# A change to a kernel

A Trainium2 kernel in raw Bass. Each change is traced through the code before it is run; then its result is given, and at the end why.

## The inputs

From the reference program:

~~~python
kernel_name = 'mk_sandwich_d1_jaxref_r4_a9de32'
_drawn_inputs = setup_inputs
def setup_inputs(seed: int=0):
    np.random.seed(seed)
    _w = jnp.asarray
    def _L0_attn_setup():
        import jax, jax.numpy as jnp
        import numpy as np
        B, S, D, H = (2, 512, 512, 16)
        HD = D // H
        SCALE = 1.0 / np.sqrt(D).astype(np.float32)
        key = jax.random.key(seed)
        k1, k2, k3 = jax.random.split(key, 3)
        x = jax.random.normal(k1, (B, S, D), dtype=jnp.float32)
        W_qkv = jax.random.normal(k2, (3 * D, D), dtype=jnp.float32) * (1.0 / np.sqrt(D))
        W_proj = jax.random.normal(k3, (D, D), dtype=jnp.float32) * (1.0 / np.sqrt(D))
        return {'x': x, 'W_qkv': W_qkv, 'W_proj': W_proj}
    _L0_attn_in = _L0_attn_setup()
    def _L0_ffn_setup():
        import jax, jax.numpy as jnp
        import numpy as np
        B, S, D = (2, 512, 512)
        MOE_D = 352
        E = 16
        K = 6
        ALPHA = 0.001
        def _moe_forward(x, gate_w, w_gate, w_up, w_down):
            b, s, d = x.shape
            T = b * s
            h = x.reshape(T, d)
            logits = h @ gate_w.T
            scores = jax.nn.softmax(logits.astype(jnp.float32), axis=-1)
            topk_w, topk_idx = jax.lax.top_k(scores, K)
            cw = jnp.zeros((T, E), jnp.float32)
            cw = cw.at[jnp.arange(T)[:, None], topk_idx].add(topk_w)
            y = jnp.zeros((T, d), x.dtype)
            for e in range(E):
                g = h @ w_gate[e].T
                u = h @ w_up[e].T
                out = jax.nn.silu(g) * u @ w_down[e].T
                y = y + cw[:, e:e + 1].astype(x.dtype) * out
            counts = jnp.sum(jax.nn.one_hot(topk_idx.reshape(b, s * K), E, dtype=jnp.float32), axis=1)
            ce = counts * (E / (s * K))
            scores_bse = scores.reshape(b, s, E)
            aux = jnp.mean(jnp.sum(ce * scores_bse.mean(axis=1), axis=1)) * ALPHA
            return (y.reshape(b, s, d), aux)
        key = jax.random.key(seed)
        ks = jax.random.split(key, 5)
        sd = 1.0 / np.sqrt(D)
        sm = 1.0 / np.sqrt(MOE_D)
        return {'x': jax.random.normal(ks[0], (B, S, D), jnp.float32), 'gate_w': jax.random.normal(ks[1], (E, D), jnp.float32) * sd, 'w_gate': jax.random.normal(ks[2], (E, MOE_D, D), jnp.float32) * sd, 'w_up': jax.random.normal(ks[3], (E, MOE_D, D), jnp.float32) * sd, 'w_down': jax.random.normal(ks[4], (E, D, MOE_D), jnp.float32) * sm}
    _L0_ffn_in = _L0_ffn_setup()
    _d = {'L0_attn_x': _L0_attn_in['x'], 'L0_attn_W_qkv': _L0_attn_in['W_qkv'], 'L0_attn_W_proj': _L0_attn_in['W_proj'], 'L0_ffn_gate_w': _L0_ffn_in['gate_w'], 'L0_ffn_w_gate': _L0_ffn_in['w_gate'], 'L0_ffn_w_up': _L0_ffn_in['w_up'], 'L0_ffn_w_down': _L0_ffn_in['w_down']}
    _x0 = _d['L0_attn_x']
    _d['L0_attn_x'] = jax.random.normal(jax.random.fold_in(jax.random.key(seed), 1), (1, 2048, 512), dtype=_x0.dtype)
    del _x0
    return _d
def setup_inputs(seed=0):
    import zlib
    import numpy as np
    out = dict(_drawn_inputs(seed))
    spreads = {}
    factors = {}
    for name, (base, spread) in spreads.items():
        noise = np.random.default_rng([zlib.crc32(name.encode()), seed]).standard_normal(out[name].shape)
        drawn = base * np.exp(spread * noise) if base else spread * noise
        out[name] = jnp.asarray(drawn.astype(out[name].dtype))
    for name, factor in factors.items():
        out[name] = (out[name] * factor).astype(out[name].dtype)
    return out
~~~

## The kernel

This version passes the check below. Parts that the changes do not touch are left out, as marked.

~~~python
from contextlib import ExitStack
import numpy as np
import concourse.bass as bass
from concourse import mybir
F32 = mybir.dt.float32
F32R = mybir.dt.float32r
ALU = mybir.AluOpType
ACT = mybir.ActivationFunctionType
AX_X = mybir.AxisListType.X
P = 128
T, D, H = 2048, 512, 16
HD = D // H
E, F, TOPK = 16, 352, 6
KC = D // P
NT = T // P
NB = 512
NTB = T // NB
EPS = 1e-5
SCALE = float(1.0 / np.sqrt(D))
# ... lines 20 to 95 left out
def embed_qkv(nc, ctx, space, x_dram, wqkv_dram, rows, v_all, ident, ln_consts, qk_dram, multi, stack1, early_landed,
              head0_max_landed, parked, masks):
    sb = lambda n, s, d: space.enter_context(nc.sbuf_tensor(n, s, d))
    pb = lambda n, s: space.enter_context(nc.psum_tensor(n, s, F32))
# ... lines 100 to 439 left out
def attention(nc, ctx, rows, v_all, ident, qk_dram, multi, stack1, early_landed, head0_max_landed, parked, masks, flat, wproj_dram,
              wgate_dram, wproj_landed, units, spent):
    sb = lambda n, s, d: ctx.enter_context(nc.sbuf_tensor(n, s, d))
    pb = lambda n, s: ctx.enter_context(nc.psum_tensor(n, s, F32))
# ... lines 444 to 509 left out
        assert [s.num for s in spent] == list(range(spent[0].num, spent[0].num + len(spent)))
# ... lines 511 to 565 left out
    def act_part(act):
# ... lines 567 to 577 left out
        def head(h, p, visit, first, last):
            for t, (j, kp, c0) in enumerate(S_TILES):
# ... lines 580 to 587 left out
                nc.scalar.activation(prob[:, t % RING, :, c0:NB], sp_[:, t % 2, :, c0:NB], ACT.Exp,
                                     scale=SCALE).then_inc(prob_ready, 1)
# ... lines 590 to 662 left out
    def pe_part(pe):
# ... lines 664 to 710 left out
        def scores(h, p, t):
# ... lines 712 to 714 left out
            for b in range(2):
# ... lines 716 to 721 left out
                if diagonal:
                    mask = mask_k[:, :] if b and not skipped else mask_k[:, P:2 * P]
# ... lines 724 to 800 left out
F16 = mybir.dt.float16
SLOTS = T // P
FORCED = 3
STAGED = 2
TILES = (T * TOPK + E * (P - 1)) // P
QUADS = -(-(T * TOPK // P - FORCED - 3 * E) // 4)
DOUBLES = (TILES - 4 * QUADS - E - FORCED) // 2
SINGLES = TILES - 4 * QUADS - 2 * DOUBLES - FORCED
assert SINGLES >= E
KINDS = ((4, 0, QUADS), (2, QUADS, QUADS + DOUBLES), (1, QUADS + DOUBLES, QUADS + DOUBLES + SINGLES))
# ... lines 811 to 828 left out
STRIDE = SLOTS + 1
NO_SLOT = E * STRIDE
WINDOW = (E - TOPK + 1) * STRIDE
HCH = ((0, 128), (128, 128), (256, 96))
W_PARTS = tuple((c * 2 * F, (c + 1) * 2 * F) for c in range(KC)) + tuple((GU + c * D, GU + (c + 1) * D) for c in range(3))
GU_PARTS = KC
NP = len(W_PARTS)
CODE_BIT = 65536
KIND_AT = 32
# ... lines 838 to 841 left out
HOT_RING = 4
EDGES_POOL = (10, 13)
EDGE_ITEMS = [(s, k) for s in range(NT) if s not in EDGES_POOL for k in range(TOPK)]
# ... lines 845 to 858 left out
def split_plan():
    front, back = [{t: [] for t in range(TILES)} for _ in range(2)]
    for b in range(STAGED, BLOCKS):
        f, n, after_one = FIRST[b - 1], SIZE[b - 1], SIZE[b - 2] == 1
        for i in range(NP):
# ... lines 864 to 867 left out
            elif n == 1:
                (front[f] if 2 <= i < GU_PARTS else back[f + (1 if i >= GU_PARTS else -1)]).append((b, i))
            elif i < GU_PARTS:
# ... lines 871 to 875 left out
assert ([q for t in range(TILES) for q in FRONT_SPLITS[t] + BACK_SPLITS[t]] ==
        [(b, i) for b in range(STAGED, BLOCKS) for i in range(NP)])
def shared_space(ctx, nc, big, parts):
    with ExitStack() as inner:
        small = [inner.enter_context(nc.sbuf_tensor(*part)) for part in parts]
    return small, [ctx.enter_context(nc.sbuf_tensor(*one)) for one in big]
def layer_stage(nc, embed, attend, attended, x_dram, wproj_landed, w_dram, h_dram, acc_dram, list_dram, chosen_dram, out_dram, rows, flat, ident, ln_consts):
    with ExitStack() as ctx:
        sb = lambda n, s, d: ctx.enter_context(nc.sbuf_tensor(n, s, d))
        pb = lambda n, s: ctx.enter_context(nc.psum_tensor(n, s, F32))
        sem = lambda n: ctx.enter_context(nc.semaphore(n))
# ... lines 887 to 889 left out
        ((x_in, branch, cw, spare_id, token_iota,
          scratch, ones16, before16, lane_iota, edge_iota, zero16), (w_raw[1],)) = shared_space(ctx, nc, (("m_w_raw1", [P, WCOLS], F32),), (
              ("p_x_in", [P, 4, D], F32), ("p_branch", [P, 2, D], F32), ("r_cw", [P, NT, E], F32),
              ("c_spare_id", [P, 1], F32), ("c_token", [P, NT], F32),
              ("c_scratch", [P, P], F32), ("c_ones16", [P, P], F16), ("c_before16", [P, P], F16),
              ("c_lane", [P, P], F16), ("c_edge", [P, NO_SLOT], F16),
              ("c_zero16", [P, P], F16)))
        (p_at_hi, p_at_lo, zeros, turned_in, half, empty), (w_hi[1],) = shared_space(ctx, nc, (("m_w_hi1", [P, WCOLS], F32R),), (
            ("p_at_hi", [P, 2, KC, P], F32R), ("p_at_lo", [P, 2, KC, P], F32R), ("p_zeros", [P, HROW], F32),
            ("r_turned_in", [E, 4 * P], F32), ("r_half", [P, NO_SLOT], F32), ("r_empty", [P, NO_SLOT], F32)))
# ... lines 900 to 919 stand in the diff
            ("r_code", [P, NT, E], F32)))
        ids = sb("list_ids", [P, NO_SLOT + 4], I32)
        expert_of, column_of = sb("expert_of", [P, 1], I32), sb("column_of", [P, 1], I32)
        chosen_of = sb("chosen_of", [P, E], F32)
# ... lines 924 to 927 left out
        (ht,), (ht_hi, ht_lo) = shared_space(ctx, nc, (("m_ht_hi", [P, 2, KC, P], F32R), ("m_ht_lo", [P, 2, KC, P], F32R)), (
# ... lines 929 to 938 left out
        list_ps = pb("p_list_ps", [P, NB])
# ... lines 940 to 953 left out
        cw_ready, mask_ready, rank_ready, earlier_ready = sem("p_cw_ready"), sem("p_mask_ready"), sem("p_rank_ready"), sem("p_earlier_ready")
        code_ready, coded, listed = sem("p_code_ready"), sem("p_coded"), sem("p_listed")
        lane_done, edge_act, edge_dve, edge_pool = (sem(f"p_{n}") for n in ("lane_done", "edge_act", "edge_dve", "edge_pool"))
        halved, chosen_stored, chosen_landed = sem("p_halved"), sem("p_chosen_stored"), sem("p_chosen_landed")
# ... lines 958 to 964 stand in the diff
        ht_ready, ht_hi_done, ht_lo_done = sem("m_ht_ready"), sem("m_ht_hi_done"), sem("m_ht_lo_done")
        picked_done, share_done = sem("m_picked_done"), sem("m_share_done")
        g_ready, u_ready, gate_done, act_done = sem("m_g_ready"), sem("m_u_ready"), sem("m_gate_done"), sem("m_act_done")
        at_ready, at_hi_done, at_lo_done = sem("m_at_ready"), sem("m_at_hi_done"), sem("m_at_lo_done")
# ... lines 969 to 975 left out
        block = ctx.enter_context(nc.Block())
# ... lines 977 to 980 left out
        def splits_before(b):
            return (b - STAGED) * NP
        def first_in_block(t):
            return t == FIRST[BLOCK_OF[t]]
        def table_entry(table, b):
            at = next(KIND_AT * k + ENTRY[b] - lo for k, (n, lo, hi) in enumerate(KINDS) if lo <= ENTRY[b] < hi)
            return table[at:at + 1, 0:1]
        def window(k):
            return slice((TOPK - 1 - k) * STRIDE, (TOPK - 1 - k) * STRIDE + WINDOW)
        def row_id(t):
            b = BLOCK_OF[t]
            if b < FORCED:
                return ids[:, b * STRIDE:b * STRIDE + 1]
# ... lines 994 to 1009 left out
        def wait_summed(eng, t):
            if t in POOL_SUMS:
                eng.wait_ge(pool_summed, POOL_SUMS.index(t) + 1)
            else:
                eng.wait_ge(pe_summed, PE_SUMS.index(t) + 1)
# ... lines 1015 to 1017 left out
        def _(sp):
# ... lines 1019 to 1025 left out
            for t in range(LOGITS_IN[-1] + 3):
# ... lines 1027 to 1033 left out
                if t in ZERO_AT:
                    h = ZERO_AT.index(t)
# ... lines 1036 to 1038 left out
                    if h == 0:
                        sp.dma_start(h_dram[T:T + P, :], zeros[:]).then_inc(cleared, 16)
                        sp.wait_ge(wexp_lo_done, NP)
                        sp.dma_start(w_raw[0][:], w_dram[1]).then_inc(wexp_landed, 16)
                for b, (lo, hi) in enumerate(BATCHES):
# ... lines 1044 to 1047 left out
            def load_gate_up(b):
                e = sp.value_load(table_entry(expert_of, b), min_val=0, max_val=E - 1)
                sp.dma_start(raw_of(b)[:, 0:GU], w_dram[bass.ds(e, 1), :, 0:GU].rearrange("a p n -> (a p) n")
                             ).then_inc(gu_landed[b % 2], 16)
                return e
            def load_down(b, e):
                sp.dma_start(raw_of(b)[:, GU:WCOLS], w_dram[bass.ds(e, 1), :, GU:WCOLS].rearrange("a p n -> (a p) n")
                             ).then_inc(down_landed[b % 2], 16)
# ... lines 1056 to 1062 stand in the diff
            sp.wait_ge(h_landed[1], 16)
            for a, z, landed in ((0, GU, gu_landed), (GU, WCOLS, down_landed)):
                sp.dma_start(w_raw[1][:, a:z], w_dram[STAGED, :, a:z]).then_inc(landed[STAGED % 2], 16)
            sp.wait_ge(tables, TABLES)
            sp.wait_ge(ids_stored, 16)
            fetch_ids(FORCED)
            for kind, (size, lo, hi) in enumerate(KINDS):
                sp.dma_start(chosen_dram[lo:hi, :], chosen_of[KIND_AT * kind:KIND_AT * kind + hi - lo, :]).then_inc(chosen_stored, 16)
            for b in range(FORCED + 1, FORCED + AHEAD):
                fetch_ids(b)
            sp.wait_ge(chosen_stored, 16 * len(KINDS))
            sp.dma_start(chosen[:, 0:LISTED, :], chosen_dram.unsqueeze(0).to_broadcast([P, LISTED, E])).then_inc(chosen_landed, 16)
            sp.wait_ge(wexp_lo_done, 2 * NP)
            load_down(3, load_gate_up(3))
            for b in range(STAGED, BLOCKS):
                if b >= FORCED and b + AHEAD < BLOCKS:
                    done = b + AHEAD - ID_RING
                    if done >= FORCED:
# ... lines 1081 to 1083 left out
                if b + 2 < BLOCKS:
                    sp.wait_ge(w_lo_done, splits_before(b) + GU_PARTS)
                    e = load_gate_up(b + 2)
                    sp.wait_ge(w_lo_done, splits_before(b) + NP)
# ... lines 1088 to 1090 left out
            sp.dma_start(late[:], sum_rows(1, 8, NT - 1)).then_inc(folded[1], 16)
# ... lines 1092 to 1104 left out
        def _(pool):
# ... lines 1106 to 1112 left out
            def constants():
# ... lines 1114 to 1123 left out
                for kind, (size, lo, hi) in enumerate(KINDS):
                    pool.wait_ge(made, 10 + kind)
# ... lines 1126 to 1130 left out
                nc.gpsimd.memset(not_past[:], 0.0).then_inc(made, 1)
                nc.gpsimd.memset(first_row[:], 0.0).then_inc(made, 1)
                nc.gpsimd.memset(ends[:, :, 0:1], 0.0).then_inc(made, 1)
                nc.gpsimd.memset(chosen[:, LISTED:BLOCKS, :], 0.0).then_inc(made, 1)
                constant(earlier[:, 0, :], pattern=[[STRIDE, E]], base=1 - CODE_BIT // P)
                nc.gpsimd.iota(ids[:, NO_SLOT - 1:NO_SLOT + 4], pattern=[[0, 5]], base=T, channel_multiplier=1).then_inc(made, 1)
                pool.wait_ge(made, CONSTANTS - 2 - FORCED)
# ... lines 1138 to 1143 left out
            def inverse_deviation(t, which):
# ... lines 1145 to 1148 left out
                nc.gpsimd.tensor_tensor(p_veps[:, which], p_mv[:, which, j, 1:2], ln_consts[:, 0:1], ALU.add).then_inc(p_norm[which], 1)
                nc.gpsimd.tensor_scalar(p_minus[:, which], p_mv[:, which, j, 0:1], -1.0, None, ALU.mult).then_inc(p_norm[which], 1)
# ... lines 1151 to 1157 left out
            for t in range(NT + 1):
# ... lines 1159 to 1162 left out
                if t < NT:
                    pool.wait_ge(branch_ready, t + 1)
                    pool.wait_ge(x_landed[t % 4], 16 * (t // 4 + 1))
                    nc.gpsimd.tensor_tensor(rows[:, t, :], branch[:, t % 2, :], x_in[:, t % 4, :], ALU.add).then_inc(x1_ready, 1)
            for s in EDGES_POOL:
                pool.wait_ge(coded, BATCH_OF[s] + 1)
                pool.wait_ge(listed, s - HOT_RING + 1)
                for k in range(TOPK):
                    nc.gpsimd.tensor_scalar(edge_hot[:, s % HOT_RING, k, :], edge_iota[:, window(k)], codes[:, s, k:k + 1], 2.0,
                                            ALU.is_le, ALU.mult).then_inc(edge_pool, 1)
            def gather(t):
                b = BLOCK_OF[t]
                if b >= FORCED and first_in_block(t):
                    pool.wait_ge(ids_landed[b % ID_RING], 16 * ((b - FORCED) // ID_RING + 1))
# ... lines 1177 to 1203 left out
            def add_loaded(t):
                pool.wait_ge(acc_summed[LAST_LOAD_OF[t]], 16)
                nc.gpsimd.tensor_tensor(final_tile(t), final_tile(t), last_tiles(t, t + 1)[:, 0, :], ALU.add).then_inc(pool_summed, 1)
# ... lines 1207 to 1220 left out
        def _(act):
            def attention_high(t):
# ... lines 1223 to 1225 left out
                nc.scalar.activation(p_at_hi[:, t % 2].rearrange("p c q -> p (c q)"), at_ps2[:, t % 2, :],
                                     ACT.Copy).then_inc(p_at_hi_done, 1)
# ... lines 1228 to 1230 left out
            nc.scalar.activation(p_w_hi[:, 0], w_proj[:, 0, :], ACT.Copy).then_inc(p_w_hi_done, 1)
            attention_high(0)
            for c in range(1, KC):
                nc.scalar.activation(p_w_hi[:, c], w_proj[:, c, :], ACT.Copy).then_inc(p_w_hi_done, 1)
            last_output()
            def static_split(b, i):
                a, z = W_PARTS[i]
                act.wait_ge(wexp_landed, 16 * (b + 1))
                nc.scalar.activation(w_hi[b][:, a:z], w_raw[0][:, a:z], ACT.Copy).then_inc(wexp_hi_done, 1)
            edged = [0]
            def edges(count):
                for s, k in EDGE_ITEMS[edged[0]:edged[0] + count]:
                    if k == 0:
                        act.wait_ge(coded, BATCH_OF[s] + 1)
                        if s >= HOT_RING:
                            act.wait_ge(listed, s - HOT_RING + 1)
                    nc.scalar.activation(edge_hot[:, s % HOT_RING, k, :], edge_iota[:, window(k)], ACT.Sign,
                                         bias=codes[:, s, k:k + 1], scale=JUST_UNDER).then_inc(edge_act, 1)
                edged[0] += count
            def scaled_branch(s):
# ... lines 1251 to 1253 left out
                nc.scalar.activation(branch[:, s % 2, :], prj[:, s % 2, :], ACT.Identity, bias=p_shift[:, 0, s % 2],
                                     scale=p_rstd[:, 0, s % 2]).then_inc(branch_ready, 1)
            def scaled_rows(s):
# ... lines 1257 to 1260 left out
                nc.scalar.activation(hn[:, s % 4, :], rows[:, s, :], ACT.Identity, bias=p_shift[:, 1, s % 2],
                                     scale=p_rstd[:, 1, s % 2]).then_inc(hn_ready, 1)
            def copy_normal(s):
# ... lines 1264 to 1266 left out
                nc.scalar.activation(ht[:, s % 2].rearrange("p c q -> p (c q)"), ht_ps[:], ACT.Copy).then_inc(p_ht_copied, 1)
            def copy_logits(b):
# ... lines 1269 to 1272 left out
                nc.scalar.activation(turned_in[:, 0:(hi - lo) * P], logit_ps[0:E, 0:(hi - lo) * P],
                                     ACT.Copy).then_inc(logits_copied, 1)
            def exponentials(b):
                lo, hi = BATCHES[b]
                act.wait_ge(shifted, b + 1)
                nc.scalar.activation(logits[:, lo:hi], logits[:, lo:hi], ACT.Exp).then_inc(exp_done, 1)
# ... lines 1279 to 1307 left out
            copy_normal(NT - 1)
            edges(5)
            copy_logits(3)
            edges(2)
# ... lines 1312 to 1322 stand in the diff
                act.wait_ge(ht_ready, t + 1)
                if t >= 2:
                    act.wait_ge(u_ready, t - 1)
                nc.scalar.activation(ht_hi[:, t % 2].rearrange("p c q -> p (c q)"), ht_ps[:], ACT.Copy).then_inc(ht_hi_done, 1)
# ... lines 1327 to 1331 left out
            def hidden_high(t):
# ... lines 1333 to 1335 left out
                nc.scalar.activation(at_hi[:, t % 2].rearrange("p c q -> p (c q)"), at_ps[:, 0:3 * P],
                                     ACT.Copy).then_inc(at_hi_done, 1)
            def weigh(t):
# ... lines 1339 to 1342 left out
                nc.scalar.activation(y_out[:, t % 4, :], yp[t % 2], ACT.Copy, scale=share[:, t % 4, 0:1]).then_inc(y_done, 1)
            def split(b, i):
                a, z = W_PARTS[i]
                act.wait_ge((gu_landed if i < GU_PARTS else down_landed)[b % 2], raw_landed(b))
                act.wait_ge(u_ready if i < GU_PARTS else y_ready, FIRST[b - 1])
                nc.scalar.activation(w_hi[b % 2][:, a:z], raw_of(b)[:, a:z], ACT.Copy).then_inc(w_hi_done, 1)
# ... lines 1349 to 1363 left out
            for q in range(NT // 4):
# ... lines 1365 to 1369 left out
                nc.scalar.activation(minus[:, t], act_sum[:, t], ACT.Copy, scale=-1.0 / D).then_inc(act_var, 1)
# ... lines 1371 to 1373 left out
                nc.scalar.activation(veps[:, t], act_square[:, t], ACT.Copy, scale=1.0 / D, bias=EPS).then_inc(act_var, 1)
# ... lines 1375 to 1379 left out
        def _(dve):
            def attention_low(t):
                dve.wait_ge(p_at_hi_done, t + 1)
                nc.vector.tensor_tensor(p_at_lo[:, t % 2].rearrange("p c q -> p (c q)"), at_ps2[:, t % 2, :],
                                        f32(p_at_hi[:, t % 2]).rearrange("p c q -> p (c q)"),
                                        ALU.subtract).then_inc(p_at_lo_done, 1)
            def weight_low(c, lo, raw, hi):
                dve.wait_ge(p_w_hi_done, c + 1)
                nc.vector.tensor_tensor(lo, raw, f32(hi), ALU.subtract).then_inc(p_w_lo_done, 1)
            def static_low(b, i):
                a, z = W_PARTS[i]
                dve.wait_ge(wexp_hi_done, b * NP + i + 1)
                nc.vector.tensor_tensor(w_lo[b][:, a:z], w_raw[0][:, a:z], f32(w_hi[b][:, a:z]),
                                        ALU.subtract).then_inc(wexp_lo_done, 1)
# ... lines 1394 to 1397 left out
            def route_first(b):
# ... lines 1399 to 1407 left out
                nc.vector.tensor_tensor(logits[:, tiles], raw, top[:, tiles].to_broadcast([P, n, E]),
                                        ALU.subtract).then_inc(shifted, 1)
            def route_rest(b):
# ... lines 1411 to 1429 left out
                nc.vector.tensor_scalar(mask[:, tiles], rest[:, tiles, 0:E], 0.0, None, ALU.is_lt).then_inc(mask_ready, 1)
# ... lines 1431 to 1434 left out
                nc.vector.tensor_tensor(cw[:, tiles], scores[:, tiles, 0:E], mask[:, tiles], ALU.mult).then_inc(cw_ready, 1)
# ... lines 1436 to 1438 left out
                nc.vector.tensor_tensor(earlier[:, b + 1, :], earlier[:, b, :], in_batch[:], ALU.add).then_inc(earlier_ready, 1)
            def code_batch(b):
# ... lines 1441 to 1443 left out
                nc.vector.scalar_tensor_tensor(code[:, tiles], mask[:, tiles], float(CODE_BIT),
                                               rank_ps[:, 0:n * E].rearrange("p (t e) -> p t e", t=n),
                                               ALU.mult, ALU.add).then_inc(code_ready, 1)
# ... lines 1447 to 1454 left out
                nc.vector.tensor_copy(lane_f[:, tiles], lane_int[:, tiles]).then_inc(coded, 1)
            laned = [0]
            def lanes(count):
                for s, k in LANE_ITEMS[laned[0]:laned[0] + count]:
                    if k == 0:
                        dve.wait_ge(coded, BATCH_OF[s] + 1)
                        if s >= HOT_RING:
                            dve.wait_ge(listed, s - HOT_RING + 1)
                    nc.vector.tensor_scalar(lane_hot[:, s % HOT_RING, k, :], lane_iota[:], lane_f[:, s, k:k + 1],
                                            token_iota[:, s:s + 1], ALU.is_equal, ALU.mult).then_inc(lane_done, 1)
# ... lines 1465 to 1481 left out
            for t in range(NT):
# ... lines 1483 to 1495 left out
                for i in SPLIT_AT.get(t, ()):
                    static_low(0, i)
# ... lines 1498 to 1510 left out
            code_batch(3)
            lanes(len(LANE_ITEMS) - laned[0])
            listing = [0]
            def then_table(ins):
# ... lines 1515 to 1525 stand in the diff
            then_table(nc.vector.tensor_scalar(free_rows[:], rows_int[:], -P, None, ALU.bitwise_and))
            for kind, (size, lo, hi) in enumerate(KINDS):
                here, n = slice(KIND_AT * kind, KIND_AT * kind + hi - lo), size * P
                if size > 1:
                    then_table(nc.vector.tensor_scalar(whole_rows[:], free_rows[:], -n, None, ALU.bitwise_and))
                then_table(nc.vector.tensor_tensor_scan(ends[:, kind, 1:E + 1], ones_row[:], (whole_rows if size > 1 else free_rows)[:],
                                                        0.0, ALU.mult, ALU.add))
                if size > 1:
                    then_table(nc.vector.tensor_scalar(ends[:, kind, 1:E + 1], ends[:, kind, 1:E + 1], float((hi - lo) * n), None,
                                                       ALU.min))
                    then_table(nc.vector.tensor_tensor(taken[:], ends[:, kind, 1:E + 1], ends[:, kind, 0:E], ALU.subtract))
# ... lines 1537 to 1553 stand in the diff
                    dve.wait_ge(y_done, t - 3)
                if t == FIRST[FORCED]:
                    dve.wait_ge(chosen_landed, 16)
                nc.vector.tensor_tensor(picked[:, t % 4, :], gathered[:, t % 4, D:HROW], chosen[:, ENTRY[BLOCK_OF[t]], :],
                                        ALU.mult).then_inc(picked_done, 1)
# ... lines 1559 to 1561 left out
                nc.vector.tensor_tensor(ht_lo[:, t % 2].rearrange("p c q -> p (c q)"), ht_ps[:],
                                        f32(ht_hi[:, t % 2]).rearrange("p c q -> p (c q)"),
                                        ALU.subtract).then_inc(ht_lo_done, 1)
                dve.wait_ge(picked_done, t + 1)
                nc.vector.reduce_sum(share[:, t % 4, :], picked[:, t % 4, :], AX_X).then_inc(share_done, 1)
            def hidden_low(t):
# ... lines 1568 to 1570 left out
                nc.vector.tensor_tensor(at_lo[:, t % 2].rearrange("p c q -> p (c q)"), at_ps[:, 0:3 * P],
                                        f32(at_hi[:, t % 2]).rearrange("p c q -> p (c q)"),
                                        ALU.subtract).then_inc(at_lo_done, 1)
            def times_gate(t):
# ... lines 1575 to 1578 left out
                nc.vector.tensor_tensor(act_f[:, t % 2, :], up[:, 0:F], gate[:, t % 2, :], ALU.mult).then_inc(act_done, 1)
            def low(b, i):
                a, z = W_PARTS[i]
                dve.wait_ge(w_hi_done, splits_before(b) + i + 1)
                nc.vector.tensor_tensor(w_lo[b % 2][:, a:z], raw_of(b)[:, a:z], f32(w_hi[b % 2][:, a:z]),
# ... lines 1584 to 1590 stand in the diff
                    low(b, i)
                if t:
                    hidden_low(t - 1)
                if t + 1 < TILES:
# ... lines 1595 to 1602 left out
            def statistics(q):
                by_dve = slice(4 * q, 4 * q + BY_ACT)
# ... lines 1605 to 1611 left out
                nc.vector.tensor_scalar(minus[:, by_dve], mv[:, by_dve, 0:1], -1.0, None, ALU.mult)
                nc.vector.tensor_scalar(veps[:, by_dve], mv[:, by_dve, 1:2], EPS, None, ALU.add).then_inc(veps_done, 1)
            statistics(0)
            for q in range(NT // 4):
# ... lines 1616 to 1618 left out
                for t in range(4 * q, 4 * q + 4):
                    dve.wait_ge(centred, t + 1)
                    nc.vector.scalar_tensor_tensor(rows[:, t, :], final_tile(t), rstd[:, t, 0:1], rows[:, t, :],
                                                   ALU.mult, ALU.add).then_inc(out_ready, 1)
        @block.tensor
        def _(pe):
# ... lines 1625 to 1672 left out
            def rank(b):
# ... lines 1674 to 1681 left out
                nc.tensor.matmul(spread, ones16[:], earlier[:, b:b + 1, :].to_broadcast([P, n, E]), start=True,
                                 stop=False, skip_group_check=True)
                for s in range(n - 1):
                    nc.tensor.matmul(spread[:, s + 1:n], ones16[:], mask[:, lo + s:lo + s + 1, :].to_broadcast([P, n - 1 - s, E]),
# ... lines 1686 to 1707 stand in the diff
            for t in range(NT):
                if t + 1 < NT:
                    turn_attention(t + 1)
                for b in range(len(BATCHES)):
# ... lines 1712 to 1723 left out
                if t in LISTS_AT:
                    list_tokens(LISTS_AT[t])
# ... lines 1726 to 1728 left out
            list_tokens(6)
            router_logits(NT - 2)
            turn_normal(NT - 1)
            list_tokens(7)
            router_logits(NT - 1)
            list_tokens(8)
            turn_logits(3)
            list_tokens(9)
            list_tokens(10)
            rank(3)
# ... lines 1739 to 1746 stand in the diff
                if t:
                    pe.wait_ge(ht_lo_done, t)
                for c in range(KC):
                    last = nc.tensor.transpose(ht_ps[:, c * P:(c + 1) * P], gathered[:, t % 4, c * P:(c + 1) * P], ident[:])
                last.then_inc(ht_ready, 1)
            def hidden(t, m, bank, ready):
                w, b = BLOCK_OF[t] % 2, BLOCK_OF[t]
                for c in range(KC):
                    if first_in_block(t) and bank is gp:
                        if b < STAGED:
                            pe.wait_ge(wexp_lo_done, b * NP + c + 1)
                        else:
                            pe.wait_ge(w_lo_done, splits_before(b) + c + 1)
                    cols = slice(c * 2 * F + m * F, c * 2 * F + (m + 1) * F)
# ... lines 1761 to 1763 left out
            def turn_hidden(t):
# ... lines 1765 to 1769 left out
                for c, (f0, n) in enumerate(HCH):
                    last = nc.tensor.transpose(at_ps[0:n, c * P:(c + 1) * P], act_f[:, t % 2, f0:f0 + n], ident[:])
                last.then_inc(at_ready, 1)
            def down(t):
# ... lines 1774 to 1777 left out
                if first_in_block(t):
                    b = BLOCK_OF[t]
                    if b < STAGED:
                        pe.wait_ge(wexp_lo_done, (b + 1) * NP)
                    else:
                        pe.wait_ge(w_lo_done, splits_before(b) + NP)
# ... lines 1784 to 1802 left out
            pe.wait_ge(tables, TABLES)
# ... lines 1804 to 1820 left out
def build_layer(nc, x, wqkv, wproj, wgate, wexp, out):
# ... lines 1822 to 1828 left out
    with ExitStack() as ctx:
# ... lines 1830 to 1832 left out
        with nc.sbuf_tensor("multi", [P, 2, T], F32R) as multi:
            pass
        flat = ctx.enter_context(nc.sbuf_tensor("multi_raw", [P, 2 * T], F32))
        early_landed = [ctx.enter_context(nc.semaphore(f"early_landed{p}")) for p in range(2)]
        head0_max_landed = ctx.enter_context(nc.semaphore("head0_max_landed"))
        wproj_landed = ctx.enter_context(nc.semaphore("wproj_landed"))
# ... lines 1839 to 1873 left out
~~~

## The check

Each version is built for the chip and then run in the instruction-level simulator with its race detector on. The run must end, and the outputs must be finite and agree with the reference within bounds. A version can fail by a data race, a semaphore race, a deadlock, NaN or inf, wrong values, a read of memory that it has not written, or a refusal by the build. The simulator fills memory that was never written with NaN and refuses most reads of bytes that still belong to an earlier tile.

## Change 1, to the kernel above

~~~diff
--- before.py
+++ after.py
@@ -900,20 +900,20 @@
         (p_w_hi, p_w_lo), (w_lo[1],) = shared_space(ctx, nc, (("m_w_lo1", [P, WCOLS], F32R),), (
             ("p_w_hi", [P, KC, D], F32R), ("p_w_lo", [P, KC, D], F32R)))
         w_raw[0], w_hi[0], w_lo[0] = sb("m_w_raw0", [P, WCOLS], F32), sb("m_w_hi0", [P, WCOLS], F32R), sb("m_w_lo0", [P, WCOLS], F32R)
-        ((codes, code_int, lane_int, lane_f, mask, earlier, top, total, in_batch, found, unused, rows_of, rows_int, whole_rows, free_rows,
+        ((codes, code_int, lane_int, lane_f, mask, earlier, top, total, in_batch, unused, rows_of, rows_int, whole_rows, free_rows,
           taken, ends, col_part, col_sum, past_sum, lead, ones_row, block_rows, skip, not_past, first_row),
          (gathered,)) = shared_space(ctx, nc, (("gathered", [P, 4, HROW], F32),), (
              ("r_codes", [P, NT, 8], F32), ("r_code_int", [P, NT, 8], I32), ("r_lane_int", [P, NT, 8], I32),
              ("r_lane_f", [P, NT, 8], F32), ("r_mask", [P, NT, E], F16), ("r_earlier", [P, len(BATCHES) + 1, E], F16),
-             ("r_top", [P, NT, 1], F32), ("r_total", [P, NT, 1], F32), ("r_in_batch", [P, E], F32), ("t_found", [P, NO_SLOT - 1], F32), ("r_unused", [P, 592], F32),
+             ("r_top", [P, NT, 1], F32), ("r_total", [P, NT, 1], F32), ("r_in_batch", [P, E], F32), ("r_unused", [P, 863], F32),
              ("t_rows_of", [P, E], F32), ("t_rows_int", [P, E], I32), ("t_whole_rows", [P, E], I32), ("t_free_rows", [P, E], I32),
              ("t_taken", [P, E], F32), ("t_ends", [P, 3, E + 1], F32),
              ("t_col_part", [P, E], F32), ("t_col_sum", [P, 1], F32), ("t_past_sum", [P, 1], F32), ("c_lead", [P, E], F32),
              ("c_ones_row", [P, E], F32), ("c_block_rows", [P, 1], F32), ("c_skip", [P, 3, E], F32),
              ("t_not_past", [P, E + 1], F32), ("t_first_row", [P, E], F32)))
         (hn,), (y_out,) = shared_space(ctx, nc, (("m_y_out", [P, 4, D], F32),), (("p_hn", [P, 4, D], F32),))
-        (edge_hot, best, logits), (late,) = shared_space(ctx, nc, (("m_late", [P, 7, D], F32),), (
-            ("r_edge_hot", [P, HOT_RING, TOPK, WINDOW], F16), ("r_best", [P, NT, 8], F32), ("r_logits", [P, NT, E], F32)))
+        (edge_hot, best, logits, found), (late,) = shared_space(ctx, nc, (("m_late", [P, 7, D], F32),), (
+            ("r_edge_hot", [P, HOT_RING, TOPK, WINDOW], F16), ("r_best", [P, NT, 8], F32), ("r_logits", [P, NT, E], F32), ("t_found", [P, NO_SLOT - 1], F32)))
         (lane_hot, scores, rest, code), (gate, act_f, at_hi, at_lo) = shared_space(ctx, nc, (
             ("m_gate", [P, 2, F], F32), ("m_act", [P, 2, F], F32), ("m_at_hi", [P, 2, 3, P], F32R), ("m_at_lo", [P, 2, 3, P], F32R)), (
             ("r_lane_hot", [P, HOT_RING, TOPK, P], F16), ("r_scores", [P, NT, E + 2], F32), ("r_rest", [P, NT, E + 2], F32),
@@ -958,7 +958,8 @@
         ids_made, ids_stored = sem("p_ids_made"), sem("p_ids_stored")
         counted, tables = sem("p_counted"), sem("p_tables")
         CONSTANTS = 23 + FORCED
-        TABLES = 30
+        TABLES = 32
+        FIXED = (FORCED - 1) * STRIDE + 1
         gu_landed, down_landed = [[sem(f"m_{n}_landed{i}") for i in range(2)] for n in ("gu", "down")]
         w_hi_done, w_lo_done = sem("m_w_hi_done"), sem("m_w_lo_done")
         ids_landed, h_landed = [sem(f"m_ids_landed{i}") for i in range(ID_RING)], [sem(f"m_h_landed{i}") for i in range(4)]
@@ -1056,7 +1057,7 @@
             def fetch_ids(b):
                 col, n = sp.value_load(table_entry(column_of, b), min_val=0, max_val=NO_SLOT), max(SIZE[b], 2)
                 sp.dma_start(row_ids[:, b % ID_RING, 0:n], list_dram[:, bass.ds(col, n)]).then_inc(ids_landed[b % ID_RING], 16)
-            sp.wait_ge(ids_made, 1)
+            sp.wait_ge(ids_made, 2)
             sp.dma_start(list_dram, ids[:]).then_inc(ids_stored, 16)
             sp.wait_ge(x1_ready, NT)
             sp.wait_ge(cw_stored, 16 * len(BATCHES))
@@ -1312,11 +1313,13 @@
             exponentials(3)
             edges(len(EDGE_ITEMS) - edged[0])
             act.wait_ge(listed, NT)
-            nc.scalar.activation(half[:], list_ps[:, 0:NO_SLOT], ACT.Copy, scale=0.5).then_inc(halved, 1)
+            nc.scalar.activation(half[:, 0:FIXED + 1], list_ps[:, 0:FIXED + 1], ACT.Copy, scale=0.5).then_inc(halved, 1)
+            act.wait_ge(tables, 1)
+            nc.scalar.activation(half[:, FIXED + 1:NO_SLOT], list_ps[:, FIXED + 1:NO_SLOT], ACT.Copy, scale=0.5).then_inc(halved, 1)
             act.wait_ge(cleared, 48)
             act.wait_ge(proj_ready, NT)
             act.wait_ge(p_at_lo_done, NT)
-            act.wait_ge(ids_made, 1)
+            act.wait_ge(ids_made, 2)
             for i in range(NP):
                 static_split(1, i)
             def high_part(t):
@@ -1515,11 +1518,13 @@
                 listing[0] += 1
                 ins.then_inc(tables, 1)
                 dve.wait_ge(tables, listing[0])
-            dve.wait_ge(halved, 1)
-            then_table(nc.vector.scalar_tensor_tensor(found[:], list_ps[:, 0:NO_SLOT - 1], 0.5, half[:, 1:NO_SLOT],
-                                                      ALU.mult, ALU.subtract))
-            then_table(nc.vector.tensor_scalar(empty[:, 0:NO_SLOT - 1], found[:], 0.0, spare_id[:, 0:1], ALU.is_equal, ALU.mult))
-            nc.vector.scalar_tensor_tensor(ids[:, 0:NO_SLOT - 1], found[:], -1.0, empty[:, 0:NO_SLOT - 1], ALU.add, ALU.add).then_inc(ids_made, 1)
+            for n, (lo, hi) in enumerate(((0, FIXED), (FIXED, NO_SLOT - 1))):
+                dve.wait_ge(halved, n + 1)
+                then_table(nc.vector.scalar_tensor_tensor(found[:, lo:hi], list_ps[:, lo:hi], 0.5, half[:, lo + 1:hi + 1],
+                                                          ALU.mult, ALU.subtract))
+                then_table(nc.vector.tensor_scalar(empty[:, lo:hi], found[:, lo:hi], 0.0, spare_id[:, 0:1], ALU.is_equal, ALU.mult))
+                nc.vector.scalar_tensor_tensor(ids[:, lo:hi], found[:, lo:hi], -1.0, empty[:, lo:hi], ALU.add, ALU.add
+                                               ).then_inc(ids_made, 1)
             dve.wait_ge(counted, 1)
             then_table(nc.vector.tensor_tensor(rows_of[:], rank_ps[:, 0:E], lead[:], ALU.add))
             then_table(nc.vector.tensor_scalar(rows_int[:], rows_of[:], 0.0, None, ALU.max))
@@ -1537,17 +1542,18 @@
                     then_table(nc.vector.tensor_tensor(skip[:, kind + 1, :], skip[:, kind, :], taken[:], ALU.add))
                     then_table(nc.vector.tensor_tensor(free_rows[:], free_rows[:], taken[:], ALU.subtract))
                 then_table(nc.vector.tensor_scalar(not_past[here, :], ends[here, kind, :], block_rows[here, 0:1], None, ALU.is_le))
-            then_table(nc.vector.reduce_sum(past_sum[:], not_past[:, 1:E + 1], AX_X))
-            then_table(nc.vector.tensor_scalar(expert_of[:], past_sum[:], float(E - 1), None, ALU.min))
-            for kind, (size, lo, hi) in enumerate(KINDS):
-                here = slice(KIND_AT * kind, KIND_AT * kind + hi - lo)
-                then_table(nc.vector.scalar_tensor_tensor(first_row[here, :], skip[here, kind, :], block_rows[here, 0:1],
-                                                          ends[here, kind, 0:E], ALU.add, ALU.subtract))
-            then_table(nc.vector.tensor_tensor(chosen_of[:], not_past[:, 0:E], not_past[:, 1:E + 1], ALU.subtract))
-            then_table(nc.vector.tensor_tensor(col_part[:], chosen_of[:], first_row[:], ALU.mult))
-            then_table(nc.vector.reduce_sum(col_sum[:], col_part[:], AX_X))
-            then_table(nc.vector.tensor_scalar(column_of[:], col_sum[:], 1.0 / P, float(NO_SLOT), ALU.mult, ALU.add))
-            assert listing[0] == TABLES, listing
+            def finish_tables():
+                then_table(nc.vector.reduce_sum(past_sum[:], not_past[:, 1:E + 1], AX_X))
+                then_table(nc.vector.tensor_scalar(expert_of[:], past_sum[:], float(E - 1), None, ALU.min))
+                for kind, (size, lo, hi) in enumerate(KINDS):
+                    here = slice(KIND_AT * kind, KIND_AT * kind + hi - lo)
+                    then_table(nc.vector.scalar_tensor_tensor(first_row[here, :], skip[here, kind, :], block_rows[here, 0:1],
+                                                              ends[here, kind, 0:E], ALU.add, ALU.subtract))
+                then_table(nc.vector.tensor_tensor(chosen_of[:], not_past[:, 0:E], not_past[:, 1:E + 1], ALU.subtract))
+                then_table(nc.vector.tensor_tensor(col_part[:], chosen_of[:], first_row[:], ALU.mult))
+                then_table(nc.vector.reduce_sum(col_sum[:], col_part[:], AX_X))
+                then_table(nc.vector.tensor_scalar(column_of[:], col_sum[:], 1.0 / P, float(NO_SLOT), ALU.mult, ALU.add))
+                assert listing[0] == TABLES, listing
             def low_part(t):
                 dve.wait_ge(h_landed[t % 4], 16 * (t // 4 + 1))
                 if t >= 4:
@@ -1584,7 +1590,10 @@
                                         ALU.subtract).then_inc(w_lo_done, 1)
             nc.vector.memset(at_ps[:, 2 * P:3 * P], 0.0).then_inc(hidden_cleared, 1)
             low_part(0)
-            for i in range(NP):
+            for i in range(GU_PARTS):
+                static_low(1, i)
+            finish_tables()
+            for i in range(GU_PARTS, NP):
                 static_low(1, i)
             for t in range(TILES):
                 for b, i in FRONT_SPLITS[t]:
@@ -1686,22 +1695,25 @@
                                      start=False, stop=False, skip_group_check=True)
                 nc.tensor.matmul(spread, before16[:], mask[:, lo:hi, :], start=False, stop=True,
                                  skip_group_check=True).then_inc(rank_ready, 1)
+            def list_one(s, k):
+                pe.wait_ge(lane_done, TOPK * s + k + 1)
+                if s in EDGES_POOL:
+                    pe.wait_ge(edge_pool, TOPK * EDGES_POOL.index(s) + k + 1)
+                else:
+                    pe.wait_ge(edge_act, EDGE_ITEMS.index((s, k)) + 1)
+                return nc.tensor.matmul(list_ps[:, window(k)], lane_hot[:, s % HOT_RING, k, :], edge_hot[:, s % HOT_RING, k, :],
+                                        start=False, stop=s == NT - 1 and k == TOPK - 1, skip_group_check=True)
             def list_tokens(s):
-                if s < NT - 1:
-                    pe.wait_ge(lane_done, TOPK * (s + 1))
+                pe.wait_ge(lane_done, TOPK * (s + 1))
                 if s in EDGES_POOL:
                     pe.wait_ge(edge_pool, TOPK * (EDGES_POOL.index(s) + 1))
-                elif s < NT - 1:
+                else:
                     pe.wait_ge(edge_act, EDGE_ITEMS.index((s, TOPK - 1)) + 1)
                 if s == 0:
                     nc.tensor.matmul(list_ps[:, 0:NO_SLOT], zero16[:], edge_iota[:], start=True, stop=False, skip_group_check=True)
                 for k in range(TOPK):
-                    if s == NT - 1:
-                        pe.wait_ge(lane_done, TOPK * s + k + 1)
-                        pe.wait_ge(edge_act, EDGE_ITEMS.index((s, k)) + 1)
                     last = nc.tensor.matmul(list_ps[:, window(k)], lane_hot[:, s % HOT_RING, k, :],
-                                            edge_hot[:, s % HOT_RING, k, :], start=False,
-                                            stop=s == NT - 1 and k == TOPK - 1, skip_group_check=True)
+                                            edge_hot[:, s % HOT_RING, k, :], start=False, stop=False, skip_group_check=True)
                 last.then_inc(listed, 1)
             turn_attention(0)
             last_values()
@@ -1739,8 +1751,21 @@
             pe.wait_ge(code_ready, len(BATCHES))
             pe.wait_ge(earlier_ready, len(BATCHES))
             nc.tensor.matmul(rank_ps[:, 0:E], ones16[:], earlier[:, len(BATCHES), :], start=True, stop=True).then_inc(counted, 1)
-            for s in (11, 12, 14, 13, 15):
-                list_tokens(s)
+            list_tokens(11)
+            list_tokens(12)
+            for k in range(4):
+                list_one(13, k)
+            for k in range(TOPK):
+                list_one(14, k)
+            for k in range(2):
+                list_one(15, k)
+            list_one(13, 4)
+            for k in range(2, 4):
+                list_one(15, k)
+            list_one(13, 5)
+            for k in range(4, TOPK):
+                last = list_one(15, k)
+            last.then_inc(listed, 3)
             def turn_rows(t):
                 pe.wait_ge(h_landed[t % 4], 16 * (t // 4 + 1))
                 pe.wait_ge(p_ht_copied, NT)
~~~

### Trace

1. Hunks in order.
 - `found` leaves the space shared with `gathered` and joins the one shared with `late`; `r_unused` grows from 592 to 863 floats.
 - `TABLES` goes from 30 to 32, and `FIXED` is new.
 - SP waits for `ids_made` 2 before storing `ids`.
 - ACT writes `half` in two pieces with a `tables` 1 wait between them, then waits for `ids_made` 2.
 - DVE makes `found`, `empty` and `ids` in two column ranges.
 - The tail of the tables becomes `finish_tables()`, called after `low_part(0)` and four `static_low(1, i)`.
 - PE gets `list_one`, a new order for slots 13 to 15, and one `listed` increment of 3.

2. Space. `NO_SLOT` = 16·17 = 272, so `found` has 271 floats = 1084 bytes. 271 + 592 = 863, so everything after `r_unused` keeps its offset. In the other group, `edge_hot` is 4·6·187·2 = 8976 bytes, `best` 512, `logits` 1024 and `found` 1084: 11596 in all, below `late` at 7·512·4 = 14336. The visible load of `late` is SP's last part, after the block loop. `found` has its own bytes beside `logits`, and each range is written before it is read.

3. Column ranges. `FIXED` = 2·17+1 = 35. The first ACT piece writes `half` 0..35, and DVE reads `half[:, 1:36]`. The second writes 36..271, and DVE reads `half[:, 36:272]`. `found` and `empty` cover 0..34, then 35..270. Column 271 of `ids` comes from Pool's iota. No column is missed.

4. Do ACT and DVE meet in the `list_ps` bank? DVE waits for `halved` 1, reads `list_ps`, and raises `tables` to 1. ACT's second read waits for that. DVE's second read waits for `halved` 2. Between them DVE touches only SBUF (`empty`, `ids`). The reads alternate strictly, so there is no collision. Each DVE instruction has one PSUM tensor input, which is within the one-PSUM-input limit in the Trainium skill's "PSUM — Partial Sum Buffer". The two-way handshake is not a cycle, because each wait needs only an earlier step.

5. Same-engine hazards. `then_table` waits after `found` and after `empty`, so the third instruction reads landed data. The first `ids` write has no DVE wait on its own `ids_made` increment behind it, but the next instructions write other columns. The two `ids_made` increments come from the in-order DVE, with waits between, so `ids_made` 1 means the first range.

6. Who may proceed at `ids_made` 1? `row_id` for b < 3 uses columns 0, 17 and 34, all in the first range. Later `ids` writes start at column 35, so gather offsets are not overwritten. Pool's exact wait is left out. `gathered` rows appear to be D+E = 528 floats, 2112 bytes: slots start at 0, 2112, 4224 and 6336. `codes` through `in_batch` end at 2912 and the padding ends at 2912+3452 = 6364, so the table tensors lie only in slot 3. Slots 0 to 2 hold nothing that the second range or `finish_tables` reads; moving `found` removed the one overlap in slot 1. Codes, lanes and masks were consumed before `listed` 16, which precedes `halved`.

7. Slot 3 during the delayed tables. Tile 3 belongs to block 3, and `gather` waits for `ids_landed`. That fetch follows SP's `sp.wait_ge(tables, TABLES)`. All DVE table reads are then complete, so slot 3 is protected.

8. Other overlays. `half` and `empty` lie under `w_hi[1]`; `act.wait_ge(ids_made, 2)` precedes `static_split(1, i)`. `spare_id` lies under `w_raw[1]`; SP's wait for `ids_made` 2 comes before its load of block 2. `static_low(1, i)` writes `w_lo[1]`, where no input of `finish_tables` lies. `w_raw[0]` is reloaded by `load_gate_up(3)` only after `wexp_lo_done` 14.

9. Table count. The passing order had 30 with one found/empty pair; a second pair gives 32, and the function form keeps the same calls. The assert sits inside `finish_tables`, after the last call, so it sees 32. `not_past`, `ends` and `skip` were landed by `then_table` before the function starts.

10. Listing. `list_tokens` 0..12 gives `listed` 13, and the last matmul adds 3, giving 16. The largest ring wait is for slot 15: `listed` 12, meaning lists 0..11, with ring place 3 freed by list 11. Nothing printed waits for 14 or 15. Slots 13, 14 and 15 use ring places 1, 2, 3 and each (s, k) appears once: 13 has 0-3, 4, 5; 14 has 0-5; 15 has 0-1, 2-3, 4-5. The final one is (15, 5), which carries stop. `edge_pool` for slot 13 is 6+k+1, and `edge_act` uses the index in `EDGE_ITEMS`. `lane_done` = 6s+k+1 fits an ascending lane order; `LANE_ITEMS` itself is left out. TensorE matmuls complete in program order ("TensorE: Matmul & The Clock Gate"), so one increment on the last covers all.

11. Does `low_part(0)` ahead of the tables close a cycle? It waits for `h_landed[0]`, then needs `ht_ps` and `ht_hi`. Gather 0 uses a forced column and needs no table. ACT's `static_split(1, i)` needs `wexp_landed` 32, whose load depends on block 0's lows. `high_part(0)` needs `ht_ready` 1 from PE's `turn_rows(0)`. PE has `pe.wait_ge(tables, TABLES)` in its main part. If the first `turn_rows` came after it, DVE would never reach `finish_tables`. The lines on either side (1784-1802 and 1804-1820) are left out. `turn_rows` itself has only `h_landed`, `p_ht_copied` and `ht_lo_done` waits, none on tables, so no printed line makes a cycle.

12. `static_low(1, 0..3)` waits only for ACT's splits, which need `ids_made` 2, already raised. SP stands at `tables` 32 until DVE finishes, and nothing in steps 8 or 11 needs SP in that window beyond the loads of blocks 1 and 2, which are issued earlier. `chosen` for tile 0 does not need `chosen_landed`, which is waited for only at `FIRST[FORCED]`.

13. Weighing. No printed line yields a fault. The riskiest new access is Pool's early gather while DVE works on the second range and the delayed tables; the disjoint columns from 35 on, the relocated `found`, and `ids_landed` behind `tables` 32 cover it. The remaining risk is a deadlock, should PE's unseen order put `turn_rows(0)` behind its table wait. The forecast is a pass.

Verdict before the run: it passes the check (chance of passing: 83 in 100).

### Result

The version passed the check.

## Why change 1 passed

A near version failed with a data race:

~~~text
PsumBankConflict: PSUM bank conflict (core 0): DVE READ(p_list_ps) and the earlier Activation READ(p_list_ps) both use PSUM bank 7, partitions 0-31, and nothing orders them: the earlier instruction is Activation instruction #835 and engine DVE is only synchronized with Activation instructions through #834.
Prior Instruction I-5493 : ACT Activation out=[dt.float32@r_half_set+36:[[272, 128], [1, 236]]] in=[dt.float32@p_list_ps_set+36:[[512, 128], [1, 236]], 0, 0.5, 0] func=ActivationFunctionType.Copy  update:S[p_halved]++1
[cut]
~~~

From that version to this one (the hunks that bear on the fault; 2 others are left out):

~~~diff
--- before.py
+++ after.py
@@ -1315,4 +1315,5 @@
             act.wait_ge(listed, NT)
             nc.scalar.activation(half[:, 0:FIXED + 1], list_ps[:, 0:FIXED + 1], ACT.Copy, scale=0.5).then_inc(halved, 1)
+            act.wait_ge(tables, 1)
             nc.scalar.activation(half[:, FIXED + 1:NO_SLOT], list_ps[:, FIXED + 1:NO_SLOT], ACT.Copy, scale=0.5).then_inc(halved, 1)
             act.wait_ge(cleared, 48)
~~~

The splitting of the `half` copy is where this could most easily break. ACT now reads `list_ps` twice, and DVE reads the same bank after the first piece, released by `dve.wait_ge(halved, 1)`. `act.wait_ge(tables, 1)` keeps the two apart: DVE's first `found` instruction makes that increment, so ACT's second read starts only after DVE's first has completed. DVE's second read waits for `halved` 2.

The near version lacks that wait. Its message names I-5493, the ACT copy of 236 columns from column 36, against a DVE read of `p_list_ps` in bank 7, with DVE synchronized only through #834. #834 is likely the first piece and the DVE read the first `found` instruction, since only that one runs on `halved` 1.

The columns do not matter. The rule is in the Trainium skill's "PSUM — Partial Sum Buffer": two engines on one bank and quadrant collide, reads against reads included, and the message applies it too.

The diff also moves `found` out of the space of `gathered`. There its bytes 2912 to 3996 lay in slot 1 (2112 to 4224), which a gather could fill while DVE still used the second range if Pool's left-out wait is for `ids_made` 1; the message does not show that overlap.

On a chip. No chip run of this version is shown, and a pass in the simulator leaves that open.

The trace in hindsight. The forecast was right, and Step 4 decided it: it orders the reads of `list_ps` through `halved` 1, `tables` 1 and `halved` 2. The numbers recount: `WINDOW` 187, 11596 bytes against 14336, slot 3 from 6336 with padding to 6364, `listed` 13 plus 3. Step 6 also found the slot 1 overlap that the move of `found` removes. Steps 6, 10 and 11 rested partly on left-out lines: Pool's wait before its gathers, `LANE_ITEMS`, and the place of PE's first `turn_rows` against its `tables` wait. The pass settles the open doubt of step 11, a deadlock: DVE does reach `finish_tables` after `low_part(0)`.

To carry over. When one PSUM read is split so that a second engine can start after the first piece, check that the remaining piece is ordered against that engine's read of the same bank and quadrant, even when both only read and their columns differ.
